# Layer 1 rope-and-split schedule pulled earlier, and layer 0 projection products moved by one PSUM bank ahead of attention

A Trainium2 kernel in raw Bass, reviewed for correctness before it was run.

## The reference

~~~python
import numpy as np
import jax
import jax.numpy as jnp
def _softmax(x, axis=-1):
    return jax.nn.softmax(x, axis=axis)
def _gelu(x):
    return jax.nn.gelu(x, approximate=True)
def _silu(x):
    return jax.nn.silu(x)
def _sigmoid(x):
    return jax.nn.sigmoid(x)
def _layernorm(x, axis=-1, eps=1e-05):
    m = jnp.mean(x, axis=axis, keepdims=True)
    v = jnp.var(x, axis=axis, keepdims=True)
    return (x - m) / jnp.sqrt(v + eps)
def _scatter_add(tgt, idx, src, axis=0):
    return tgt.at[idx].add(src)
def _segment_sum(src, seg, n):
    return jax.ops.segment_sum(src, seg, n)
kernel_name = 'mk_prb_d2_jaxref_r8_932597'
def setup_inputs(seed: int=0):
    np.random.seed(seed)
    _w = jnp.asarray
    def _L0_attn_setup():
        import jax, jax.numpy as jnp
        import numpy as np
        import math
        D_MODEL = 512
        NUM_HEADS = 32
        D_HEAD = D_MODEL // NUM_HEADS
        key = jax.random.key(seed)
        ks = jax.random.split(key, 9)
        B, N = (1, 256)
        s_d = 1.0 / math.sqrt(D_MODEL)
        x = jax.random.normal(ks[0], (B, N, D_MODEL), dtype=jnp.float32)
        Wq = jax.random.normal(ks[1], (D_MODEL, D_MODEL), dtype=jnp.float32) * s_d
        bq = jax.random.normal(ks[2], (D_MODEL,), dtype=jnp.float32) * s_d
        Wk = jax.random.normal(ks[3], (D_MODEL, D_HEAD), dtype=jnp.float32) * s_d
        bk = jax.random.normal(ks[4], (D_HEAD,), dtype=jnp.float32) * s_d
        Wv = jax.random.normal(ks[5], (D_MODEL, D_HEAD), dtype=jnp.float32) * s_d
        bv = jax.random.normal(ks[6], (D_HEAD,), dtype=jnp.float32) * s_d
        Wo = jax.random.normal(ks[7], (D_MODEL, D_MODEL), dtype=jnp.float32) * s_d
        bo = jax.random.normal(ks[8], (D_MODEL,), dtype=jnp.float32) * s_d
        return {'x': x, 'Wq': Wq, 'bq': bq, 'Wk': Wk, 'bk': bk, 'Wv': Wv, 'bv': bv, 'Wo': Wo, 'bo': bo}
    _L0_attn_in = _L0_attn_setup()
    def _L0_ffn_setup():
        import jax, jax.numpy as jnp
        import numpy as np
        H = 512
        I = 1376
        B, S = (2, 256)
        key = jax.random.key(seed)
        k1, k2, k3 = jax.random.split(key, 3)
        x = jax.random.normal(k1, (B, S, H), dtype=jnp.float32)
        w_gate_up = jax.random.normal(k2, (2 * I, H), dtype=jnp.float32) * 0.02
        w_down = jax.random.normal(k3, (H, I), dtype=jnp.float32) * 0.02
        return {'x': x, 'w_gate_up': w_gate_up, 'w_down': w_down}
    _L0_ffn_in = _L0_ffn_setup()
    def _L1_attn_setup():
        import jax, jax.numpy as jnp
        import numpy as np
        import math
        DIM = 512
        N_HEADS = 32
        N_KV_HEADS = 8
        HEAD_DIM = DIM // N_HEADS
        N_REP = N_HEADS // N_KV_HEADS
        ROPE_BASE = 10000.0
        def apply_rotary_emb(x):
            b, s, h, d = x.shape
            inv_freq = 1.0 / ROPE_BASE ** (jnp.arange(0, d, 2, dtype=jnp.float32) / d)
            pos = jnp.arange(s, dtype=jnp.float32)
            ang = pos[:, None] * inv_freq[None, :]
            cos = jnp.cos(ang)[None, :, None, :]
            sin = jnp.sin(ang)[None, :, None, :]
            xr = x.reshape(b, s, h, d // 2, 2)
            x0, x1 = (xr[..., 0], xr[..., 1])
            out = jnp.stack([x0 * cos - x1 * sin, x0 * sin + x1 * cos], axis=-1)
            return out.reshape(b, s, h, d)
        key = jax.random.key(seed)
        ks = jax.random.split(key, 5)
        sc = 1.0 / math.sqrt(DIM)
        return {'x': jax.random.normal(ks[0], (2, 256, DIM), dtype=jnp.float32), 'Wq': jax.random.normal(ks[1], (DIM, N_HEADS * HEAD_DIM), dtype=jnp.float32) * sc, 'Wk': jax.random.normal(ks[2], (DIM, N_KV_HEADS * HEAD_DIM), dtype=jnp.float32) * sc, 'Wv': jax.random.normal(ks[3], (DIM, N_KV_HEADS * HEAD_DIM), dtype=jnp.float32) * sc, 'Wo': jax.random.normal(ks[4], (N_HEADS * HEAD_DIM, DIM), dtype=jnp.float32) * sc}
    _L1_attn_in = _L1_attn_setup()
    def _L1_ffn_setup():
        import jax, jax.numpy as jnp
        import numpy as np
        B, S, D, O, E, R = (2, 512, 512, 512, 8, 16)
        TOP_K = 2
        SCALING = 32.0 / 16.0
        key = jax.random.key(seed)
        k = jax.random.split(key, 6)
        x = jax.random.normal(k[0], (B, S, D), dtype=jnp.float32)
        W_base = jax.random.normal(k[1], (O, D), dtype=jnp.float32) * 0.02
        b_base = jax.random.normal(k[2], (O,), dtype=jnp.float32) * 0.02
        W_router = jax.random.normal(k[3], (E, D), dtype=jnp.float32) * 0.01
        lora_A = jax.random.normal(k[4], (E, R, D), dtype=jnp.float32) * (1.0 / np.sqrt(D))
        lora_B = jax.random.normal(k[5], (E, O, R), dtype=jnp.float32) * 0.02
        return {'x': x, 'W_base': W_base, 'b_base': b_base, 'W_router': W_router, 'lora_A': lora_A, 'lora_B': lora_B}
    _L1_ffn_in = _L1_ffn_setup()
    _d = {'L0_attn_x': _L0_attn_in['x'], 'L0_attn_Wq': _L0_attn_in['Wq'], 'L0_attn_bq': _L0_attn_in['bq'], 'L0_attn_Wk': _L0_attn_in['Wk'], 'L0_attn_bk': _L0_attn_in['bk'], 'L0_attn_Wv': _L0_attn_in['Wv'], 'L0_attn_bv': _L0_attn_in['bv'], 'L0_attn_Wo': _L0_attn_in['Wo'], 'L0_attn_bo': _L0_attn_in['bo'], 'L0_ffn_w_gate_up': _L0_ffn_in['w_gate_up'], 'L0_ffn_w_down': _L0_ffn_in['w_down'], 'L1_attn_Wq': _L1_attn_in['Wq'], 'L1_attn_Wk': _L1_attn_in['Wk'], 'L1_attn_Wv': _L1_attn_in['Wv'], 'L1_attn_Wo': _L1_attn_in['Wo'], 'L1_ffn_W_base': _L1_ffn_in['W_base'], 'L1_ffn_b_base': _L1_ffn_in['b_base'], 'L1_ffn_W_router': _L1_ffn_in['W_router'], 'L1_ffn_lora_A': _L1_ffn_in['lora_A'], 'L1_ffn_lora_B': _L1_ffn_in['lora_B']}
    _x0 = _d['L0_attn_x']
    _d['L0_attn_x'] = jax.random.normal(jax.random.fold_in(jax.random.key(seed), 1), (2, 1024, 512), dtype=_x0.dtype)
    del _x0
    return _d
def reference(L0_attn_x, L0_attn_Wq, L0_attn_bq, L0_attn_Wk, L0_attn_bk, L0_attn_Wv, L0_attn_bv, L0_attn_Wo, L0_attn_bo, L0_ffn_w_gate_up, L0_ffn_w_down, L1_attn_Wq, L1_attn_Wk, L1_attn_Wv, L1_attn_Wo, L1_ffn_W_base, L1_ffn_b_base, L1_ffn_W_router, L1_ffn_lora_A, L1_ffn_lora_B):
    def _L0_attn_ref(x, Wq, bq, Wk, bk, Wv, bv, Wo, bo):
        import jax, jax.numpy as jnp
        import numpy as np
        import math
        D_MODEL = 512
        NUM_HEADS = 32
        D_HEAD = D_MODEL // NUM_HEADS
        B, N, D = x.shape
        H, d_h = (NUM_HEADS, D_HEAD)
        Q = (x @ Wq + bq).reshape(B, N, H, d_h)
        K = x @ Wk + bk
        V = x @ Wv + bv
        scale = 1.0 / math.sqrt(d_h)
        attn = jnp.einsum('bnhd,bkd->bhnk', Q, K) * scale
        attn = jax.nn.softmax(attn, axis=-1)
        out = jnp.einsum('bhnk,bkd->bnhd', attn, V).reshape(B, N, D)
        return out @ Wo + bo
    def _L0_ffn_ref(x, w_gate_up, w_down):
        import jax, jax.numpy as jnp
        import numpy as np
        H = 512
        I = 1376
        B, S = (2, 256)
        gate_up = jnp.einsum('bsh,oh->bso', x, w_gate_up)
        d = gate_up.shape[-1] // 2
        h = jax.nn.silu(gate_up[..., :d]) * gate_up[..., d:]
        return jnp.einsum('bsi,hi->bsh', h, w_down)
    def _L1_attn_ref(x, Wq, Wk, Wv, Wo):
        import jax, jax.numpy as jnp
        import numpy as np
        import math
        DIM = 512
        N_HEADS = 32
        N_KV_HEADS = 8
        HEAD_DIM = DIM // N_HEADS
        N_REP = N_HEADS // N_KV_HEADS
        ROPE_BASE = 10000.0
        def apply_rotary_emb(x):
            b, s, h, d = x.shape
            inv_freq = 1.0 / ROPE_BASE ** (jnp.arange(0, d, 2, dtype=jnp.float32) / d)
            pos = jnp.arange(s, dtype=jnp.float32)
            ang = pos[:, None] * inv_freq[None, :]
            cos = jnp.cos(ang)[None, :, None, :]
            sin = jnp.sin(ang)[None, :, None, :]
            xr = x.reshape(b, s, h, d // 2, 2)
            x0, x1 = (xr[..., 0], xr[..., 1])
            out = jnp.stack([x0 * cos - x1 * sin, x0 * sin + x1 * cos], axis=-1)
            return out.reshape(b, s, h, d)
        b, s, _ = x.shape
        xq = (x @ Wq).reshape(b, s, N_HEADS, HEAD_DIM)
        xk = (x @ Wk).reshape(b, s, N_KV_HEADS, HEAD_DIM)
        xv = (x @ Wv).reshape(b, s, N_KV_HEADS, HEAD_DIM)
        xq = apply_rotary_emb(xq)
        xk = apply_rotary_emb(xk)
        xk = jnp.repeat(xk, N_REP, axis=2)
        xv = jnp.repeat(xv, N_REP, axis=2)
        scores = jnp.einsum('bqhd,bkhd->bhqk', xq, xk) / math.sqrt(HEAD_DIM)
        causal = jnp.tril(jnp.ones((s, s), dtype=bool))
        scores = jnp.where(causal[None, None], scores, -jnp.inf)
        probs = jax.nn.softmax(scores.astype(jnp.float32), axis=-1).astype(xq.dtype)
        out = jnp.einsum('bhqk,bkhd->bqhd', probs, xv).reshape(b, s, N_HEADS * HEAD_DIM)
        return out @ Wo
    def _L1_ffn_ref(x, W_base, b_base, W_router, lora_A, lora_B):
        import jax, jax.numpy as jnp
        import numpy as np
        B, S, D, O, E, R = (2, 512, 512, 512, 8, 16)
        TOP_K = 2
        SCALING = 32.0 / 16.0
        d = x.shape[-1]
        n_experts = W_router.shape[0]
        xf = x.reshape(-1, d)
        logits = xf @ W_router.T
        probs = jax.nn.softmax(logits, axis=-1)
        topk_p, topk_i = jax.lax.top_k(probs, TOP_K)
        topk_p = topk_p / jnp.sum(topk_p, axis=-1, keepdims=True)
        w = jnp.sum(jax.nn.one_hot(topk_i, n_experts, dtype=xf.dtype) * topk_p[..., None], axis=1)
        h = jnp.einsum('td,erd->ter', xf, lora_A)
        lora_out = jnp.einsum('ter,eor,te->to', h, lora_B, w) * SCALING
        base = x @ W_base.T + b_base
        return base + lora_out.reshape(x.shape[:-1] + (W_base.shape[0],))
    x = L0_attn_x
    xn = _layernorm(x, axis=-1)
    x = x + _L0_attn_ref(xn, L0_attn_Wq, L0_attn_bq, L0_attn_Wk, L0_attn_bk, L0_attn_Wv, L0_attn_bv, L0_attn_Wo, L0_attn_bo) + _L0_ffn_ref(xn, L0_ffn_w_gate_up, L0_ffn_w_down)
    xn = _layernorm(x, axis=-1)
    x = x + _L1_attn_ref(xn, L1_attn_Wq, L1_attn_Wk, L1_attn_Wv, L1_attn_Wo) + _L1_ffn_ref(xn, L1_ffn_W_base, L1_ffn_b_base, L1_ffn_W_router, L1_ffn_lora_A, L1_ffn_lora_B)
    return x
_drawn_inputs = setup_inputs
def setup_inputs(seed=0):
    import zlib
    import numpy as np
    out = dict(_drawn_inputs(seed))
    spreads = {}
    factors = {'L0_attn_bq': 8.0, 'L0_attn_bk': 8.0, 'L1_ffn_b_base': 3.255}
    for name, (base, spread) in spreads.items():
        noise = np.random.default_rng([zlib.crc32(name.encode()), seed]).standard_normal(out[name].shape)
        drawn = base * np.exp(spread * noise) if base else spread * noise
        out[name] = jnp.asarray(drawn.astype(out[name].dtype))
    for name, factor in factors.items():
        out[name] = (out[name] * factor).astype(out[name].dtype)
    return out
~~~

## The kernel before

This version passed the check below.

Parts that the change does not touch are left out, as marked.

~~~python
from contextlib import ExitStack
import concourse.bass as bass
from concourse import mybir
ALU = mybir.AluOpType
ACT = mybir.ActivationFunctionType
BF16 = mybir.dt.bfloat16
F32 = mybir.dt.float32
F32R = mybir.dt.float32r
U32 = mybir.dt.uint32
AX_X = mybir.AxisListType.X
P = 128
B, N, D = 2, 1024, 512
T = B * N
TT = T // P
KC = D // P
CH = 512
NCH = T // CH
H, DH = 32, 16
HG = 4
NG = H // HG
KT = N // P
QC = N // CH
TPC = CH // P
F = 1376
FT = -(-F // P)
E, R = 8, 16
W_SLOTS = 3
ROUNDS = [list(range(j, min(j + W_SLOTS, FT))) for j in range(0, FT, W_SLOTS)]
EPS = 1e-5
SCALE = 1.0 / DH ** 0.5
MASKED = -1e30
LOWEST = -3e38
SLOTS = 3
GROUPS = B * NG
SP_RING, PQ = 3, 2
P_RING = PQ * HG
BURST_AT = 3
COPY_AT = 3
HI_LAG = 2
PARTS = [2, 3]
ROWS = [3 * DH, 6 * DH]
M_DMAS = [4, 2]
OFFSET = [0, 2]
ROW_COST = [0, 700]
MROWS = 2
HALF = P // 2
XN_RING = [4, TT]
NX = TPC * HG
MAX_END = [1.0, 0.95]
LAST_MAX_END = [0.42, 0.0]
AHEAD = [6, NX]
FIRST_PROJ = [7, 2]
STEPS_PER_QUAD = 3
O_BYTES = 128
T_BANKS = (0, 1, 2, 7)
HWT_RING = 8
ROPES = [[2 * t, 2 * t + 1] for t in range(10)] + [[20, 21], [22], [], [], [], []]
PRODUCTS = [[5 + 2 * t, 6 + 2 * t] for t in range(7)] + [[19]] + [[]] * 8
FIRST_MAXIMA = [(10, 1), (11, 1), (12, 1), (13, 1), (14, 1), (14, 3), (15, 1), (16, 1), (17, 1), (17, 3), (18, 1), (19, 1)]
ROWS_AT = [17, 20]
SLOT0_AT = [5, 10]
LOAD_AT = [20, 17]
FIRST_BLOCKS = [(0, KC), (0, 0), (1, KC), (1, 0), (0, 1), (0, 2), (0, 3), (1, 1), (1, 2), (1, 3)]
CHUNK_THROUGH = [7, 10]
def block_of(l, i):
    if l == 0 and i < len(FIRST_BLOCKS):
        return FIRST_BLOCKS[i]
    c, r = divmod(i, KC + 1)
    return c, (r + KC) % (KC + 1)
def chunk_order(r):
    return (2, 3, 0, 1) if r == len(ROUNDS) - 1 else tuple(range(NCH))
def width_f(j):
    return min(P, F - j * P)
def main_items(causal, qc, n=0):
    kts = TPC * (qc + 1) if causal else KT
    heads = (0, 2, 1, 3) if n == GROUPS - 1 and not causal else range(HG)
    return [(kt, h, max(0, kt - TPC * qc) * P if causal else 0) for kt in range(kts) for h in heads]
def weight_views(t, j):
    w = width_f(j)
    gu = KC * 2 * P
    return (t[:, 0:gu].rearrange("p (q c) -> p q c", c=P)[:, :, 0:w], t[0:w, gu:gu + D])
def row0(h):
    return HALF * (h // 2)
NORMS = [(None, c, None, k) for c in range(QC) for k in (0, 2)]
def head_sets(causal, c, qt):
    together = min(HG, 2 * CH // segment(causal, c, qt))
    if together == 1:
# ... lines 88 to 127 left out
def build(nc, x, wq0, bq0, wk0, bk0, wv0, bv0, wo0, bo0, wgu, wdn, wq1, wk1, wv1, wo1,
          wbase, bbase, wrt, la, lb, rcos, rsin, out):
    ctx = ExitStack()
    with ctx:
        def sb(name, shape, dt=F32):
            return ctx.enter_context(nc.sbuf_tensor(name, shape, dt))
        def sem(name):
            return ctx.enter_context(nc.semaphore(name))
        qparts = [nc.dram_tensor(f"qparts{l}", [B * H, PARTS[l] * DH, N], (F32, BF16)[l], kind="Internal").ap() for l in (0, 1)]
        kparts = [nc.dram_tensor(f"kparts{l}", [B * kv, PARTS[l] * DH, N], (F32, BF16)[l], kind="Internal").ap()
# ... lines 138 to 140 left out
        with ExitStack() as own:
            wq_lo = own.enter_context(nc.sbuf_tensor("wq_lo", [P, KC, D], F32R))
            wkv_parts = own.enter_context(nc.sbuf_tensor("wkv_parts", [P, KC, 256], F32R))
# ... lines 144 to 146 left out
        with ExitStack() as own:
            wb_hi = own.enter_context(nc.sbuf_tensor("wb_hi", [P, KC, D], F32R))
# ... lines 149 to 152 left out
        with ExitStack() as own:
            xb_hi = own.enter_context(nc.sbuf_tensor("xb_hi", [P, 2, KC, P], F32R))
            xb_lo = own.enter_context(nc.sbuf_tensor("xb_lo", [P, 2, KC, P], F32R))
# ... lines 156 to 169 left out
        with ExitStack() as own:
            def fb(name, shape, dt=F32):
                return own.enter_context(nc.sbuf_tensor(name, shape, dt))
            GU = KC * 2 * P
# ... lines 174 to 176 left out
            h_lo = fb("h_lo", [P, 2, CH], F32R)
            x_hi = fb("x_hi", [P, 2, KC, CH], F32R)
            x_lo = [fb("x_lo0", [P, KC, CH], F32R)]
            sil = fb("sil", [P, 2, CH])
            w_raw = fb("w_raw", [P, 2, GU + D])
            hid = fb("hid", [P, 2, CH])
            x_lo.append(fb("x_lo1", [P, KC, CH], F32R))
            xn0 = fb("xn0", [P, XN_RING[0], D])
        with ExitStack() as own:
            fb("below_wq", [P, 26 * 1024 - KC * D])
            wq_hi = fb("wq_hi", [P, KC, D], F32R)
        NQ = KC + 1
        SLOT = HG * N // 2 + N
        PROJECTION = NQ * (2 + PARTS[0]) * CH + 2 * N
# ... lines 191 to 196 left out
        XO = P_RING * CH + QC * CH + NCH * P
# ... lines 198 to 202 left out
        AR = 26 * 1024
# ... lines 204 to 259 left out
        LAST = (GROUPS - 1) % SLOTS
# ... lines 261 to 274 left out
        ps = ctx.enter_context(nc.psum_tensor("ps", [P, 8 * CH], F32))
        def bank(i, n=1):
            return ps[:, i * CH:(i + n) * CH]
        def sems(l):
            names = (
                     "eps_done sqrt_done xn_ready xn_T xnT_ready acc_biased q_ready q32_ready hi_done "
                     "lo_done v_ready v_done v_slot_ready s_ready p_ready pv_done o_copied x_ready "
                     "x_done mhi_done m_ready inv_ready norm_ready on_ready y2_ready y2_evac wo_hi_done "
                     "wo_ready xo_hi_done xo_ready ").split()
            names += ((
                     "gu_ready silu_done prod_done hhi_done hid_done whi_done w_ready xhi_done xc_ready x0_hi x0_lo wq_hi_done wq_ready xq_hi_done xq_ready slot_free y_ready "
                     "y_evac ").split(), (
                     "rope_done rest_ready mid_done p_masked hl_ready hl_sb gap_done egap_done wb_hi_done wb_ready xb_hi_done xb_ready base_done ones_ready hw_done hwT_ready hwT_sb b_ready b_evac ").split())[l]
            S = {n: sem(f"{n}_{l}") for n in names}
# ... lines 289 to 300 left out
        L = [sems(0), sems(1)]
# ... lines 302 to 311 left out
        KVW = [DH, NG * DH]
        V_STEPS = [NCH, TT]
# ... lines 314 to 317 left out
        def _(sp):
# ... lines 319 to 326 left out
            def load_projections(l):
                S = L[l]
# ... lines 329 to 340 left out
            def load_ffn0(js):
                S = L[0]
# ... lines 343 to 351 left out
            def load_ffn1():
                S = L[1]
# ... lines 354 to 358 left out
            def store_parts(l, i):
                S = L[l]
# ... lines 361 to 376 left out
            def load_slot(l, n):
                S = L[l]
# ... lines 379 to 382 left out
                if l:
                    for row, rows in ((0, 3 * DH), (3 * DH, 2 * DH), (5 * DH, DH)):
                        for c in range(QC):
                            sp.dma_start(q_slot1[u][row:row + rows, c, :, :],
                                         q[:, 0:rows, c * CH:(c + 1) * CH].rearrange("h r q -> r h q")).then_inc(S["slot_in"][u], 16)
                    for row, s in ((0, 0), (1, 0), (2, 0), (3, 1), (4, 1), (5, 2)):
                        sp.dma_start(k_slot1[u][row * DH:(row + 1) * DH, :],
# ... lines 390 to 403 left out
            def max_rows(l, u, c, m):
                S = L[l]
# ... lines 406 to 417 left out
            def store_o(l, n, c):
                S = L[l]
# ... lines 420 to 428 left out
            def attention(l):
                S = L[l]
# ... lines 431 to 483 left out
            for l in (0, 1):
                S = L[l]
# ... lines 486 to 491 left out
            S = L[1]
# ... lines 493 to 498 left out
        def _(pool):
# ... lines 500 to 518 left out
            for l in (0, 1):
                S = L[l]
# ... lines 521 to 590 left out
        def _(act):
            for l in (0, 1):
                S = L[l]
# ... lines 594 to 626 left out
                if l == 0:
                    def x_high(r, c):
                        act.wait_ge(S["xnT_ready"], TT if r else (c + 1) * TPC)
                        act.activation(x_hi[:, c % 2, :, :], xnT[:, :, c * CH:(c + 1) * CH], ACT.Copy).then_inc(S["xhi_done"], 1)
                    def projection_weight_high():
                        act.wait_ge(S["wp_in"], 16 * 6)
                        act.activation(wq_hi[:, :, :], w_q[:, :, :], ACT.Copy).then_inc(S["wq_hi_done"], 1)
                        act.activation(wkv_hi, w_kv[:, :, 0:2 * DH], ACT.Copy).then_inc(S["wq_hi_done"], 1)
                    def x_high_again(c, k):
                        act.wait_ge(S["q_ready"], CHUNK_THROUGH[c - QC])
                        act.activation(x_hi[:, c % 2, k, :], xnT[:, k, c * CH:(c + 1) * CH], ACT.Copy).then_inc(S["xq_hi_done"], 1)
                    def x_high_first():
                        act.wait_ge(S["xnT_ready"], TPC)
                        for k in range(KC):
                            act.activation(x_hi[:, 0, k, :], xnT[:, k, 0:CH], ACT.Copy).then_inc(S["xhi_done" if k == KC - 1 else "x0_hi"], 1)
                    def w_high(j):
                        r, n = divmod(j, W_SLOTS)
# ... lines 644 to 646 left out
                        elif r:
                            act.wait_ge(S["y_ready"], TT * r)
                        for raw, hi in zip(weight_views(w_raw[:, j % 2, :], j), weight_views(w_hi[:, n, :], j)):
                            act.activation(hi, raw, ACT.Copy).then_inc(S["whi_done"], 1)
                    def gate(r, at, n):
                        j = ROUNDS[r][n]
# ... lines 653 to 689 left out
                def high(i, src, bias):
                    c, m = block_of(l, i)
                    use, u = divmod(i, NQ)
                    rows = DH if (m == KC and l == 0) else P
                    if use:
                        act.wait_ge(S["q_out"][u], use * (16 * PARTS[l]))
                    dst = part1[u][0:rows, 0, :] if l else part0[u][0:rows, 0, :]
                    act.activation(dst, src[0:rows, :], ACT.Identity, bias=bias).then_inc(S["hi_done"], 1)
                def high_roped(i):
                    act.wait_ge(S["rope_done"], i + 1)
# ... lines 700 to 704 left out
                def whole(i):
# ... lines 706 to 711 left out
                    if l == 0:
                        rows = 2 * DH if m == KC else P
                        bias = bias_q[:, m:m + 1] if m < KC else bias_kv[:, 0:1]
                        high(i, src, bias if m < KC else bias_kv[0:DH, 0:1])
                        act.activation(q32[u][0:rows, :], src[0:rows, :], ACT.Identity, bias=bias).then_inc(S["q32_ready"], 1)
                    else:
                        act.activation(q32[u], src, ACT.Copy).then_inc(S["q32_ready"], 1)
                def split(i):
                    if HI_LAG <= i < NCH * NQ + HI_LAG:
                        high_roped(i - HI_LAG)
                    if i > HI_LAG:
                        middle(i - HI_LAG - 1)
                def copy_hwT(t):
                    act.wait_ge(S["hwT_ready"], t + 1)
                    act.activation(hwT[:, t % HWT_RING, :], bank(7)[:, 0:P], ACT.Copy).then_inc(S["hwT_sb"], 1)
                def copy_v(t):
                    b, kt = divmod(t, KT)
                    act.wait_ge(S["v_ready"], t + 1)
                    src = bank(7)[:, 0:KVW[1]].rearrange("p (h d) -> p h d", h=NG)
                    act.activation(v_all[:, b * NG:(b + 1) * NG, kt, 0:DH], src, ACT.Copy).then_inc(S["v_done"], 1)
                if l == 0:
                    act.activation(exp_table[:, :], bias_q[:, 0:1], ACT.Exp, scale=0.0)
                    for i in range(NCH * NQ):
                        whole(i)
                        if i == CHUNK_THROUGH[0] - 1:
                            for k in range(KC):
                                x_high_again(QC, k)
                        if CHUNK_THROUGH[1] <= i < CHUNK_THROUGH[1] + KC:
                            x_high_again(QC + 1, i - CHUNK_THROUGH[1])
                else:
                    for i in range(NQ):
                        whole(i)
                        if i in (1, 2):
                            base_high(i + 1)
                    copy_hwT(0)
                    copied = NQ
                    for t in range(TT):
                        if t < TT - 1:
                            copy_hwT(t + 1)
                        if t < TT - 4:
                            base_high(t + 4)
                        for r in ROPES[t]:
                            while copied < products_through(t - 1) and copied <= r + 2:
                                whole(copied)
                                copied += 1
                            split(r)
                    for t in range(TT):
                        copy_v(t)
                group_items = per_group[l]
                if l:
                    act.wait_ge(S["lo_done"], NCH * NQ)
                act.wait_ge(S["v_ready"], V_STEPS[l])
                for c in range(QC):
                    act.sem_inc(S["o_out"][c], O_BYTES)
                act.sem_inc(S["p_ready"], SP_RING)
                def xo_high(c, k):
                    if c < QC:
                        act.wait_ge(S["x_done"], norms_through(l == 1))
                    else:
                        act.wait_ge(S["on_ready"], (c - QC) * KC + k + 1)
                        act.wait_ge(S["y2_ready"], (c - 1) * TPC)
                    act.activation(xo_hi[:, c % 2, k, :], xnT[:, k, c * CH:(c + 1) * CH], ACT.Copy).then_inc(S["xo_hi_done"], 1)
                def attend():
                    local = 0
                    halves = 0
                    def copy_o(n, c, through):
                        act.wait_ge(S["pv_done"], through + PQ)
                        act.wait_ge(S["o_out"][c], (n + 1) * O_BYTES)
                        act.activation(o_sb[c], bank(7), ACT.Copy).then_inc(S["o_copied"], 1)
                    before = None
                    for n in range(GROUPS):
                        for c in range(QC):
                            for i, (kt, h, q0) in enumerate(main_items(l == 1, c, n)):
                                act.wait_ge(S["s_ready"], local + 1)
                                if h == 0:
                                    act.wait_ge(S["pv_done"], local // HG + 1)
                                if l == 0 and local < NQ:
                                    act.wait_ge(S["lo_done"], NCH * NQ - NQ + 1 + local)
                                act.activation(prob[local % P_RING][:, q0:CH], bank(local % SP_RING)[:, q0:CH],
                                               ACT.Exp, scale=SCALE).then_inc(S["p_ready"], 1)
                                local += 1
                                if i == COPY_AT and before:
                                    copy_o(*before)
# ... lines 795 to 799 left out
                                if n == GROUPS - 2 and h == 0 and halves < 2 * KC:
                                    xo_high(*divmod(halves, KC))
                                    halves += 1
                            before = (n, c, local // HG)
                    copy_o(*before)
                attend()
# ... lines 806 to 811 left out
        def _(dve):
# ... lines 813 to 824 left out
            def aggregate(l, g):
                S = L[l]
# ... lines 827 to 833 left out
            def normalise(l, g):
                S = L[l]
# ... lines 836 to 853 left out
            for l in (0, 1):
                S = L[l]
                if l == 0:
                    def x_low(i):
                        c = chunk_order(i // NCH)[i % NCH]
                        dve.wait_ge(S["xhi_done"], i + 1)
                        dve.tensor_tensor(x_lo[c % 2][:, :, :], xnT[:, :, c * CH:(c + 1) * CH], x_hi[:, c % 2, :, :].bitcast(F32),
                                          ALU.subtract).then_inc(S["xc_ready"], 1)
                    def x_low_first():
                        for k in range(KC):
                            dve.wait_ge(*((S["xhi_done"], 1) if k == KC - 1 else (S["x0_hi"], k + 1)))
                            dve.tensor_tensor(x_lo[0][:, k, :], xnT[:, k, 0:CH], x_hi[:, 0, k, :].bitcast(F32),
                                              ALU.subtract).then_inc(S["xc_ready" if k == KC - 1 else "x0_lo"], 1)
                    def w_low(j):
                        n = j % W_SLOTS
                        dve.wait_ge(S["whi_done"], 2 * (j + 1))
                        last = None
                        for raw, hi, lo in zip(weight_views(w_raw[:, j % 2, :], j), weight_views(w_hi[:, n, :], j),
                                               weight_views(w_lo[:, n, :], j)):
                            last = dve.tensor_tensor(lo, raw, hi.bitcast(F32), ALU.subtract)
                        last.then_inc(S["w_ready"], 1)
                    def hidden(r, at, n):
                        w = width_f(ROUNDS[r][n])
# ... lines 877 to 973 left out
                def x_low_again(c, k):
                    dve.wait_ge(S["xq_hi_done"], (c - QC) * KC + k + 1)
                    dve.tensor_tensor(x_lo[c % 2][:, k, :], xnT[:, k, c * CH:(c + 1) * CH], x_hi[:, c % 2, k, :].bitcast(F32),
                                      ALU.subtract).then_inc(S["xq_ready"], 1)
                def rope(i):
                    c, m = block_of(l, i)[0], i % NQ
                    pos = slice(c % QC * CH, (c % QC + 1) * CH)
                    dve.wait_ge(S["q32_ready"], i + 1)
                    chained(dve.stream_shuffle(rest[m], q32[m], swap))
                    wait_chain()
# ... lines 984 to 987 left out
                def lower(i):
                    m = i % NQ
                    rows = DH if block_of(l, i)[1] == KC else P
                    dve.wait_ge(S["hi_done"], i + 1)
                    dve.wait_ge(S["q32_ready"], i + 1)
                    dve.tensor_tensor(part0[m][0:rows, 1, :], q32[m][0:rows, :], part0[m][0:rows, 0, :].bitcast(F32),
                                      ALU.subtract).then_inc(S["lo_done"], 1)
# ... lines 995 to 1002 left out
                def maximum(j, n, c, qt, h):
# ... lines 1004 to 1014 left out
                    hi = (negm1 if l else negm0)[c][0:NX, 0, :]
                    dve.tensor_scalar(hi, src[0:NX, 0:P], -1.0, None, ALU.mult).then_inc(S["mhi_done"], 1)
                    low = (negm1 if l else negm0)[c][0:NX, 1, :]
                    dve.wait_ge(S["mhi_done"], n * QC + c + 1)
# ... lines 1019 to 1138 left out
        def _(pe):
            def passes(out_, hi_w, lo_w, hi_x, lo_x, start, stop):
                pe.matmul(out_, hi_w, hi_x, start=start, stop=False)
                pe.matmul(out_, hi_w, lo_x, start=False, stop=False)
                return pe.matmul(out_, lo_w, hi_x, start=False, stop=stop)
            pe.wait_ge(const_b, 3)
            for l in (0, 1):
                S = L[l]
                def transpose_x(t):
# ... lines 1148 to 1151 left out
                    for k in range(KC):
                        last = pe.transpose(dst[:, k * P:(k + 1) * P], xn[l][t % XN_RING[l]][:, k * P:(k + 1) * P], ident[:, :])
                    last.then_inc(S["xn_T"], 1)
                if l == 0:
                    for t in range(TPC):
# ... lines 1157 to 1159 left out
                    def chunk_of_round(r, js, at):
# ... lines 1161 to 1163 left out
                        def down(n):
# ... lines 1165 to 1169 left out
                            for t in range(TPC):
                                q = slice(t * P, (t + 1) * P)
                                last = passes(bank(4 + t), h_hi[0:w, n % 2, q], h_lo[0:w, n % 2, q], w_hi[0:w, n, GU:GU + D],
                                              w_lo[0:w, n, GU:GU + D], n == 0, n == len(js) - 1)
                                if n == len(js) - 1:
                                    last.then_inc(S["y_ready"], 1)
                            if n < len(js) - 1:
                                last.then_inc(S["slot_free"], 1)
                        if r or c:
                            pe.wait_ge(S["xc_ready"], NCH * r + at + 1)
                        for n, j in enumerate(js):
# ... lines 1181 to 1183 left out
                            for g in range(2):
                                for k in range(KC):
                                    if r == c == n == g == 0:
                                        pe.wait_ge(*((S["xc_ready"], 1) if k == KC - 1 else (S["x0_lo"], k + 1)))
                                    f0 = (2 * k + g) * P
                                    last = passes(bank(2 * g + n % 2)[0:w, :], w_hi[:, n, f0:f0 + w], w_lo[:, n, f0:f0 + w],
                                                  x_hi[:, p, k, :], x_lo[p][:, k, :], k == 0, k == KC - 1)
                            last.then_inc(S["gu_ready"], 1)
                            if n == 0 and r == 0 and c < NCH - 1:
                                pe.wait_ge(S["y_evac"], c * TPC + 1)
# ... lines 1194 to 1201 left out
                else:
                    def lora_in(g):
                        for t in range(g * TPC, (g + 1) * TPC):
# ... lines 1205 to 1209 left out
                            for k in range(KC):
                                last = pe.matmul(bank(3 + t % 4)[:, 0:E * R + E], xnT[:, k, t * P:(t + 1) * P], w_ar[:, k, :],
                                                 start=(k == 0), stop=(k == KC - 1))
                            last.then_inc(S["hl_ready"], 1)
                    for t in range(3 * TPC):
                        transpose_x(t)
# ... lines 1216 to 1222 left out
                    def base_product(t):
# ... lines 1224 to 1226 left out
                        for k in range(KC):
                            last = passes(bank(3 + t % 4), xb_hi[:, t % 2, k, :], xb_lo[:, t % 2, k, :], wb_hi[:, k, :], wb_lo[:, k, :], k == 0, False)
                        last.then_inc(S["base_done"], 1)
                    def transpose_hw(t):
                        pe.wait_ge(S["hw_done"], t + 1)
# ... lines 1232 to 1240 left out
                def broadcast(dsts, c, k0):
                    for a in range(TPC):
                        for k, dst in enumerate(dsts, k0):
                            rows = slice(32 * k, 32 * (k + 1))
                            mm = pe.matmul(dst[:, a * P:(a + 1) * P], sel[rows, a, :], inv[rows, c, :], start=True, stop=True,
                                           tile_position=(32 * k, 0))
                    return mm
# ... lines 1248 to 1255 left out
                def tail_step(step):
# ... lines 1257 to 1270 left out
                    if k == 0:
# ... lines 1272 to 1274 left out
                        pe.wait_ge(S["m_ready"], GROUPS * QC)
                    last = passes(dst, xo_hi[:, c % 2, k, q], xo_lo[:, c % 2, k, q], wo_hi[:, k, :], wo_lo[:, k, :], k == 0, k == KC - 1)
                    if k == KC - 1:
                        last.then_inc(S["y2_ready"], 1)
                steps_in_all = (TT + 2) * KC
                before_end = 6 * KC + 1
# ... lines 1281 to 1284 left out
                def max_piece(j, n, c, qt, h, k0, k1, w, of, opens, closes):
# ... lines 1286 to 1301 left out
                    if causal:
                        last = pe.matmul(dst[:, k0:k1], q_slot1[u][0:ROWS[1], c, h, qt * P:(qt + 1) * P], k_slot1[u][0:ROWS[1], k0:k1],
                                         start=True, stop=k1 < w or masked_by_vector(causal, c))
                        if k1 == w and not masked_by_vector(causal, c):
                            last = pe.matmul(dst[:, w - P:w], identb[:, :], mask_qk[:, N - P:N], start=False, stop=True)
                    else:
                        r = row0(h)
                        last = pe.matmul(dst[:, k0:k1], q_slot[u][r:r + ROWS[0], c, h % 2, qt * P:(qt + 1) * P].bitcast(F32R),
                                         k_slot[u][r:r + ROWS[0], k0:k1].bitcast(F32R), start=True, stop=True, tile_position=(r, 0))
                    if closes:
                        last.then_inc(S["x_ready"], 1)
                def pieces(n, lo, hi):
                    r = []
                    for e, item in enumerate(blocks[n]):
                        if not lo <= e < hi:
                            continue
                        if item[2] is None:
# ... lines 1319 to 1344 left out
                def transpose_v(c):
                    i = next(i for i in range(NCH * NQ) if block_of(0, i) == (c, KC))
                    pe.wait_ge(S["q32_ready"], i + 1)
                    if c:
                        pe.wait_ge(S["v_done"], c)
                    else:
                        pe.wait_ge(S["y_evac"], TT * len(ROUNDS) + 1)
                    for t in range(TPC):
                        last = pe.transpose(bank(7)[:, 2 * DH * t:2 * DH * (t + 1)], q32[i % NQ][0:2 * DH, t * P:(t + 1) * P],
                                            ident[0:2 * DH, 0:2 * DH])
                    last.then_inc(S["v_ready"], 1)
                def value_product(t):
                    pe.wait_ge(*((S["v_done"], t) if t else (S["hwT_sb"], TT)))
                    for k in range(KC):
                        last = pe.matmul(bank(7)[:, 0:kw], xnT[:, k, t * P:(t + 1) * P], w_kv[:, k, kw:2 * kw],
                                         start=(k == 0), stop=(k == KC - 1))
                    last.then_inc(S["v_ready"], 1)
                def product(i):
                    c, m = block_of(1, i)
                    if i >= 3:
                        pe.wait_ge(S["q32_ready"], i - 2)
                    for k in range(KC):
                        w = w_q[:, k, m * P:(m + 1) * P] if m < KC else w_kv[:, k, 0:P]
                        last = pe.matmul(bank(i % 3), w, xnT[:, k, c * CH:(c + 1) * CH], start=(k == 0), stop=(k == KC - 1))
                    last.then_inc(S["q_ready"], 1)
                def product_of_parts(i, k):
                    c, m = block_of(0, i)
                    if k == 0 and i >= 3:
                        pe.wait_ge(S["q32_ready"], i - 2)
                    if c >= QC and i % NQ == 0:
                        pe.wait_ge(S["xq_ready"], (c - QC) * KC + k + 1)
                    cols = slice(m * P, (m + 1) * P)
                    hi, lo = (wq_hi[:, k, cols], wq_lo[:, k, cols]) if m < KC else (wkv_hi[:, k, :], wkv_lo[:, k, :])
                    rows = P if m < KC else 2 * DH
                    last = passes(bank(i % 3)[0:rows, :], hi, lo, x_hi[:, c % 2, k, :], x_lo[c % 2][:, k, :], k == 0, k == KC - 1)
                    if k == KC - 1:
                        last.then_inc(S["q_ready"], 1)
                first = pieces(0, 0, cut(0))
                count = min(cut(0), len(blocks[0]))
                def first_maxima(items):
                    todo = [piece for piece in first if piece[0] in items]
                    if not causal:
                        todo.sort(key=lambda piece: piece[5])
                    for piece in todo:
                        if piece[0] == 0 and piece[-2]:
                            pe.wait_ge(S["slot_in"][0], 16 * 12)
                            pe.wait_ge(*((S["b_evac"], TT) if l else (S["y_evac"], TT * len(ROUNDS) + 1)))
                        max_piece(*piece)
                if l == 0:
                    for i in range(NCH * NQ):
                        for k in range(KC):
                            product_of_parts(i, k)
                            first_maxima(maxima_in_product(i, k, count))
                        if i and block_of(0, i - 1)[1] == KC:
                            transpose_v(block_of(0, i - 1)[0])
                else:
                    pe.wait_ge(S["wf_in"], 16 * 2)
                    pe.wait_ge(S["wb_ready"], 1)
                    for i in range(3):
                        product(i)
                        base_product(i)
                    for i in range(3, NQ):
                        product(i)
                    transpose_hw(0)
                    for t in range(TT):
# ... lines 1410 to 1422 left out
                def attend():
                    pending = []
                    local = 0
                    masked = 0
                    def pv_quad():
                        quad = [pending.pop(0) for _ in range(HG)]
                        pe.wait_ge(S["p_ready"], quad[-1][0] + 1 + SP_RING)
                        if quad[-1][1]:
                            pe.wait_ge(S["p_masked"], quad[-1][1])
                        for idx, _, n, c, kt, h, q0, nkt in quad:
                            if c == 0 and kt == 0 and h == 0:
                                pe.wait_ge(S["v_slot_ready"], n + 1 + SLOTS)
                            if kt == 0 and h == 0:
                                pe.wait_ge(S["o_copied"], n * QC + c + 1)
                            mm = pe.matmul(bank(7)[32 * h:32 * h + DH + 1, q0:CH], v_slot[n % SLOTS][:, kt, :], prob[idx % P_RING][:, q0:CH],
                                           start=(kt == 0), stop=(kt == nkt - 1), tile_position=(0, 32 * h))
                        mm.then_inc(S["pv_done"], 1)
                    for n in range(GROUPS):
                        u = n % SLOTS
                        has_next = n < GROUPS - 1
                        todo = pieces(n, cut(n), len(blocks[n]))
                        if has_next:
                            todo += pieces(n + 1, 0, cut(n + 1))
                            steps = pace(todo)
                        else:
                            steps = [a * LAST_MAX_END[l] for a in pace(todo)]
                            tail_at = 0
                        done = 0
                        i_g = 0
                        for c in range(QC):
                            items = main_items(causal, c, n)
                            nkt = len(items) // HG
                            for i, (kt, h, q0) in enumerate(items):
                                if i == 0:
                                    pe.wait_ge(S["m_in"][c], (n + 1) * (16 * M_DMAS[l]))
                                slot = local % SP_RING
                                if local < 2:
                                    pe.wait_ge(S["q32_ready"], NCH * NQ - 1 + local)
                                pe.wait_ge(S["p_ready"], local + 1)
                                masked += causal and kt >= TPC * c
                                if causal:
                                    mm = pe.matmul(bank(slot)[:, q0:CH], k_slot1[u][0:ROWS[1] + MROWS, kt * P:(kt + 1) * P],
                                                   q_slot1[u][0:ROWS[1] + MROWS, c, h, q0:CH], start=True, stop=True)
                                else:
                                    r = row0(h)
                                    mm = pe.matmul(bank(slot)[:, q0:CH], k_slot[u][r:r + ROWS[0] + MROWS, kt * P:(kt + 1) * P].bitcast(F32R),
                                                   q_slot[u][r:r + ROWS[0] + MROWS, c, h % 2, q0:CH].bitcast(F32R), start=True, stop=True,
                                                   tile_position=(r, 0))
                                mm.then_inc(S["s_ready"], 1)
                                pending.append((local, masked, n, c, kt, h, q0, nkt))
                                local += 1
                                i_g += 1
                                while done < len(todo) and (steps[done] < i_g or i_g == group_items):
                                    first_piece(todo[done])
                                    max_piece(*todo[done])
                                    done += 1
                                if h == BURST_AT and len(pending) > HG:
                                    pv_quad()
                                if not has_next and h == BURST_AT and i_g > HG * FIRST_PROJ[l]:
                                    for _ in range(STEPS_PER_QUAD):
                                        if tail_at < before_end:
                                            tail_step(tail_at)
                                            tail_at += 1
                    while pending:
                        pv_quad()
                    return tail_at
                for step in range(attend(), steps_in_all):
                    tail_step(step)
                pe.wait_ge(S["o_copied"], GROUPS * QC + 1)
def kernel(**inputs):
# ... lines 1493 to 1511 left out
    angle = (_np.arange(N, dtype=_np.float32)[None, :] * _np.tile(_np.repeat(freq, 2), P // DH)[:, None]).astype(_np.float32)
# ... lines 1513 to 1517 left out
    for name, a in laid.items():
        arrays[f"in_{name}"] = a
        args.append(nc.dram_tensor(f"in_{name}", a.shape, _mybir.dt.from_np(a.dtype), kind="ExternalInput").ap())
    args.append(nc.dram_tensor("out_0", (T, D), F32, kind="ExternalOutput").ap())
# ... lines 1522 to 1525 left out
~~~

## The change

The change starts the layer 1 rotary embedding and the three-way split of Q and K sooner. The first five rope steps form one batch, and ScalarE runs four of its matching `split` steps before the first `copy_hwT`. In layer 0 the projection products rotate through the three PSUM banks with an offset of one, so that the last three products land in banks 0, 1 and 2 in that order. The first three attention scores then wait for exactly the product that held their bank, and the first score can start one product earlier.

~~~diff
--- before.py
+++ after.py
@@ -53,9 +53,9 @@
 STEPS_PER_QUAD = 3
 O_BYTES = 128
 T_BANKS = (0, 1, 2, 7)
 HWT_RING = 8
-ROPES = [[2 * t, 2 * t + 1] for t in range(10)] + [[20, 21], [22], [], [], [], []]
+ROPES = [[0, 1, 2, 3, 4]] + [[3 + 2 * t, 4 + 2 * t] for t in range(1, 9)] + [[21], [22], [], [], [], [], []]
 PRODUCTS = [[5 + 2 * t, 6 + 2 * t] for t in range(7)] + [[19]] + [[]] * 8
 FIRST_MAXIMA = [(10, 1), (11, 1), (12, 1), (13, 1), (14, 1), (14, 3), (15, 1), (16, 1), (17, 1), (17, 3), (18, 1), (19, 1)]
 ROWS_AT = [17, 20]
 SLOT0_AT = [5, 10]
@@ -742,16 +742,18 @@
                     for i in range(NQ):
                         whole(i)
                         if i in (1, 2):
                             base_high(i + 1)
+                    for r in ROPES[0][:-1]:
+                        split(r)
                     copy_hwT(0)
                     copied = NQ
                     for t in range(TT):
                         if t < TT - 1:
                             copy_hwT(t + 1)
                         if t < TT - 4:
                             base_high(t + 4)
-                        for r in ROPES[t]:
+                        for r in ROPES[t] if t else ROPES[0][-1:]:
                             while copied < products_through(t - 1) and copied <= r + 2:
                                 whole(copied)
                                 copied += 1
                             split(r)
@@ -1375,9 +1377,9 @@
                         pe.wait_ge(S["xq_ready"], (c - QC) * KC + k + 1)
                     cols = slice(m * P, (m + 1) * P)
                     hi, lo = (wq_hi[:, k, cols], wq_lo[:, k, cols]) if m < KC else (wkv_hi[:, k, :], wkv_lo[:, k, :])
                     rows = P if m < KC else 2 * DH
-                    last = passes(bank(i % 3)[0:rows, :], hi, lo, x_hi[:, c % 2, k, :], x_lo[c % 2][:, k, :], k == 0, k == KC - 1)
+                    last = passes(bank((i + 1) % 3)[0:rows, :], hi, lo, x_hi[:, c % 2, k, :], x_lo[c % 2][:, k, :], k == 0, k == KC - 1)
                     if k == KC - 1:
                         last.then_inc(S["q_ready"], 1)
                 first = pieces(0, 0, cut(0))
                 count = min(cut(0), len(blocks[0]))
@@ -1455,9 +1457,11 @@
                             for i, (kt, h, q0) in enumerate(items):
                                 if i == 0:
                                     pe.wait_ge(S["m_in"][c], (n + 1) * (16 * M_DMAS[l]))
                                 slot = local % SP_RING
-                                if local < 2:
+                                if l == 0 and local < 3:
+                                    pe.wait_ge(S["q32_ready"], NCH * NQ - 2 + local)
+                                if l and local < 2:
                                     pe.wait_ge(S["q32_ready"], NCH * NQ - 1 + local)
                                 pe.wait_ge(S["p_ready"], local + 1)
                                 masked += causal and kt >= TPC * c
                                 if causal:
~~~

## The check

The check is the build for the chip, then a run in the instruction-level simulator with its race detector on. The run must end, and the outputs must be finite and agree with the reference within bounds. The ways it can end:

A. it passes
B. a data race: two accesses to the same memory (SBUF, PSUM or DRAM) that nothing orders, a PSUM bank conflict among them
C. a semaphore race: a wait that different increments can meet, or an increment or clear that is not ordered with a wait and can change what the wait sees
D. deadlock or hang: instructions wait on each other for ever, whether the build finds the cycle, the simulator stops, or the run times out
E. NaN or inf turns up in an output or on the way
F. wrong values: finite, but they differ from the reference by more than the check allows
G. a read of memory that was never written or still holds another tile's data, or an access out of bounds
H. the build refuses the kernel: no space, an operand or instruction that the hardware rules do not allow, or a check of the builder such as low-precision accumulation
I. the chip stops the program with an error

## The review, before the run

**Layer 1 schedule, counts.** `ROPES` is now [0..4], then [5,6] through [19,20], then [21], [22] and five empty trips. That makes 16 entries, equal to `TT`, and each step 0..22 appears once. ScalarE runs 0..3 before the loop and `ROPES[0][-1:]` = [4] in trip 0, so no `split` is lost or repeated.

**Layer 1 copies.** If `products_through(0)` is 7, then `whole(5)` and `whole(6)` run in trip 1 before `split(5)`. Previously they ran in trips 1 and 2. No copy runs later than before, so `product(i)` waiting on `q32_ready >= i - 2` is not starved. `q32[0]` and `q32[1]` are reused after `high_roped(0)` and `high_roped(1)`, with more slack than the old order had.

**Layer 1 deadlock risk.** `split(3)` needs `rope_done >= 2` before ScalarE reaches `copy_hwT(0)`. If VectorE waits in trip 0 for a result of `copy_hwT(0)` before its ropes, the two engines lock. That VectorE loop is not shown, so some risk remains.

**Layer 0 score waits.** With products in bank `(i + 1) % 3`, products 17, 18 and 19 sit in banks 0, 1 and 2. The new waits are `q32_ready` >= 18, 19 and 20 for scores 0, 1 and 2. They match that rotation, provided the reader uses it too.

**Layer 0 banks at entry.** Product 0 now opens bank 1 instead of bank 0. The old code already used banks 0 to 2 here, after the last `down` of the FFN, so this is safe.

**Layer 0 reader: the least trusted place.** ScalarE's `whole(i)` takes `src` from a PSUM bank and feeds `high(i, src, ...)` and the `q32` copy. The old version passed with `bank(i % 3)` on the PE side, so `src` must be `bank(i % 3)`. Layer 1's `product(i)` still uses `bank(i % 3)` with the same `whole`. No hunk touches `whole`, so the writer moved by one bank and the reader did not.

With numbers, `whole(i)` reads bank `i % 3`. Products i-1 and i+2 now write that bank.

- `whole(0)` reads bank 0, which holds old FFN gate data. Product 2 writes it next. `transpose_v(0)` runs after product 1 and waits for `q32_ready >= 1`, so this pair happens to be ordered.
- `whole(1)` reads bank 1, which holds product 0. Product 3 writes bank 1 and waits only `q32_ready >= i - 2` = 1, but the read ends with increment 2. `transpose_v(1)` waits for 3 but comes after product 3. `x_hi` for chunk 1 needs no new wait, and `FIRST_MAXIMA` begins at product 10. Nothing orders the pair.
- `whole(3)` on bank 0 against product 5 repeats this: the wait is 3 and the need is 4.
- `whole(19)` reads bank 1. Score 1 writes it after `q32_ready >= 19`, where 20 is needed.

So PE writes and ScalarE reads of one PSUM bank are unordered. The Trainium skill's PSUM page treats overlapping accesses by two engines to one bank and quadrant as a collision, and asks for semaphore guards per bank.

**Values.** Even with lucky timing, `whole(i)` copies product i-1 under block i's bias. The first K/V block would be stale gate data. All of it is finite, because banks 0 to 2 were written by the FFN, so NaN is unlikely. Mismatched values would appear only at the end of the run, while the race detector meets the bank pair during layer 0.

**Other checks.** `passes` still accumulates within one bank, with `start` at k = 0. Row counts per block are unchanged. `q_ready` and `q32_ready` increments are still 20 per layer, so the wait for 20 can be met. No allocation changes.

Chances: A 4%, B 76%, C 2%, D 5%, E 1%, F 10%, G 1%, H 0.5%, I 0.5%.

Forecast: B.

## The result

The version failed with a data race.

~~~text
PsumBankConflict: PSUM bank conflict (core 0): Activation READ(ps) and the earlier PE WRITE(ps) both use PSUM bank 1, partitions 0-31, and nothing orders them: the earlier instruction is PE instruction #1692 and engine Activation is only synchronized with PE instructions through #1672. Two engines may not access one 2048-byte PSUM bank within the same 32-partition quadrant at the same time, reads included and whether or not their bytes overlap (here partitions 0-127 on PE and 0-127 on Activation): the bank is one single-ported RAM per partition and the hardware does not arbitrate. On trn2 the NEFF runs to completion and NRT reports TRAINIUM_NC_ERROR_TYPE_PSUM_COLLISION (NRT_EXEC_COMPLETED_WITH_ERR, code 1004), a colliding read can return corrupted data and a colliding Activation or DVE write is mostly dropped; measured for every pairing of a PE write, an Activation read or write and a DVE read or write in one block, clean across quadrants and across banks. Order the two with a semaphore wait, or put them on different banks. (neuron-cc's scheduler fences such pairs, in a pass concourse does not run; Tile serializes the accesses to each PSUM bank.)
Prior Instruction I-13130 :  PE Matmult out=[dt.float32@ps_set+512:[[4096, 128], [1, 512]]] in=[dt.float32r@x_hi_set+2560:[[4096, 128], [1, 512]], dt.float32r@wq_hi_set+512:[[2048, 128], [1, 128]]] start_tensor_calc=False stop_tensor_calc=False tile_size=(128, 128) tile_position=(0, 0) 
Current Instruction I-3027 : ACT Activation wait:S[q_ready_0]>=2 out=[dt.float32r@arena_set+6144:[[26624, 128], [1, 512]]] in=[dt.float32@ps_set+512:[[4096, 128], [1, 512]], dt.float32@bias_q_set:[[4, 128], [1, 1]], 1, 0] func=ActivationFunctionType.Identity  update:S[hi_done_0]++1
~~~

## The repair

A later version passed the same check. Against the failing version:

~~~diff
--- before.py
+++ after.py
@@ -702,19 +702,19 @@
                     m = i % NQ
                     act.wait_ge(S["rest_ready"], i + 1)
                     act.activation(part1[m][:, 1, :], rest[m], ACT.Copy).then_inc(S["mid_done"], 1)
                 def whole(i):
                     c, m = block_of(l, i)
                     u = i % NQ
                     if i >= NQ:
                         act.wait_ge(S["rest_ready"] if l else S["lo_done"], i - NQ + 1)
                     act.wait_ge(S["q_ready"], i + 1)
-                    src = bank(i % 3)
+                    src = bank((i + 1 - l) % 3)
                     if l == 0:
                         rows = 2 * DH if m == KC else P
                         bias = bias_q[:, m:m + 1] if m < KC else bias_kv[:, 0:1]
                         high(i, src, bias if m < KC else bias_kv[0:DH, 0:1])
                         act.activation(q32[u][0:rows, :], src[0:rows, :], ACT.Identity, bias=bias).then_inc(S["q32_ready"], 1)
                     else:
                         act.activation(q32[u], src, ACT.Copy).then_inc(S["q32_ready"], 1)
                 def split(i):
                     if HI_LAG <= i < NCH * NQ + HI_LAG:
~~~

## Why

The change moved the writer of a PSUM ring and left its reader where it was. In layer 0, `product_of_parts` now writes `bank((i + 1) % 3)`. ScalarE's `whole(i)` still read `src = bank(i % 3)`, a line that the repair's diff shows. The reader therefore looks at the bank of product i - 1, which product i + 2 writes next.

Both instructions in the message can be placed.

- **The read.** It waits for `q_ready_0` >= 2. `whole(i)` waits for `i + 1`, so this is `whole(1)`. Its update is `hi_done_0`, so it is the activation inside `high`. It reads `ps` from element 512, which is bank 1 = 1 % 3.
- **The write.** Its moving operand is `x_hi` at offset 2560 = 2048 + 512, so c % 2 = 1 and k = 1. Its weights are `wq_hi` at offset 512, so k = 1 and m = 0. Block (1, 0) is entry 3 of `FIRST_BLOCKS`, so this is product 3, and (3 + 1) % 3 = bank 1. The other odd-chunk block with m = 0 is (3, 0), product 16, which goes to bank 2.

The instruction numbers agree. `q_ready` >= 2 reaches the end of product 1, taken as #1672. After it come four transposes of `transpose_v(0)`, twelve matmuls of product 2 and three for k = 0 of product 3. The first pass of k = 1 is then 1672 + 4 + 12 + 3 + 1 = 1692.

The printed guards that could order the two run the other way, from PE waiting on ScalarE. Product 3 waits for `q32_ready` >= i - 2 = 1, which `whole(0)` supplies. `transpose_v(0)`, earlier in PE order, asks for the same 1. `transpose_v(1)` asks for 3 but follows product 3. `whole(1)` ends with `q32_ready` = 2, and nothing before product 3 waits for it.

The wait itself is right when reader and writer use one rotation. Then product 3 writes the bank that `whole(0)` has read, and the count 1 is exactly what is needed. With the reader one bank behind, the count falls one short.

The same slip breaks the values. When `whole(1)` starts, bank 1 holds product 0, or some or all of product 3, and never product 1. The race stopped the run before any output was compared.

The repair is one line, `src = bank((i + 1 - l) % 3)`. In layer 0 it gives `(i + 1) % 3`, matching `product_of_parts`. In layer 1 it gives `i % 3`, matching `product(i)`, which still writes `bank(i % 3)`. Now `whole(1)` reads bank 2, where product 1 lies. `whole(0)` reads bank 1, and product 3's wait for 1 covers it. This is a cure: it restores the data path as well as the order, and it adds no wait.

The layer 0 score waits also fit: products 17, 18 and 19 lie in banks 0, 1 and 2, and scores 0, 1 and 2 wait for 18, 19 and 20. Those waits and the whole layer 1 schedule stay as changed in the version that passed, so they did not cause the fault.

The evidence does not settle why the detector named the k = 1 matmul and not an earlier one of product 3. Nor does it settle how many later pairs it would have reported, since it stopped at the first.

## On a chip

It would do harm: whatever the timing, `whole(i)` in layer 0 would copy a bank that does not hold product i, which follows from the code alone. If the accesses also overlap in time, the Trainium skill's PSUM page says the run ends with error 1004 and the colliding reads mostly return wrong data.

## The review in hindsight

The review found the fault and forecast the right letter. The deciding step was to look for the other end of the moved bank: "No hunk touches `whole`, so the writer moved by one bank and the reader did not." The line that sets `src` was left out, and the review recovered it from two facts: the earlier version passed with `bank(i % 3)` on PE, and layer 1's `product(i)` still uses that bank with the same `whole`.

It then named the very pair in the message: "`whole(1)` reads bank 1, which holds product 0. Product 3 writes bank 1 and waits only `q32_ready >= i - 2` = 1, but the read ends with increment 2." It also checked that `transpose_v(0)` happens to order the first pair and that `transpose_v(1)` comes too late for the second. That made a race in layer 0 more likely than a value mismatch at the end.

Its open worry, a lock between `split(3)` and VectorE in layer 1, is closed by the repaired version, which passes with that schedule unchanged.

## What to carry to other kernels

When a change shifts the index of a shared ring, find every engine that computes that index and check that writer and reader agree for each layer or mode that shares the code. A wait such as `q32_ready >= i - 2` is counted for one pairing of slot and trip, so recompute it with numbers after any shift. A reader that is one slot off gets the wrong data and can also lose its protection against the next writer, and on PSUM the second effect can show as a bank conflict before any output is compared.
